# A change to a kernel

A Trainium2 kernel in raw Bass. Each change is traced through the code before it is run; then its result is given, and at the end why.

## The inputs

The reference program's inputs, by name, type and shape:

~~~text
L0_attn_x: float32 [2, 1024, 128]
L0_attn_time_decay: float32 [128]
L0_attn_time_first: float32 [128]
L0_attn_w_tk: float32 [128, 128]
L0_attn_w_tv: float32 [128, 128]
L0_attn_w_tr: float32 [128, 128]
L0_attn_w_ck: float32 [128, 512]
L0_attn_w_cv: float32 [512, 128]
L0_attn_w_cr: float32 [128, 128]
L0_attn_ln1_g: float32 [128]
L0_attn_ln1_b: float32 [128]
L0_attn_ln2_g: float32 [128]
L0_attn_ln2_b: float32 [128]
L0_attn_mix_k: float32 [1, 1, 128]
L0_attn_mix_v: float32 [1, 1, 128]
L0_attn_mix_r: float32 [1, 1, 128]
L0_attn_cmix_k: float32 [1, 1, 128]
L0_attn_cmix_r: float32 [1, 1, 128]
L0_ffn_gw1: float32 [32, 128]
L0_ffn_gb1: float32 [32]
L0_ffn_gw2: float32 [8, 32]
L0_ffn_gb2: float32 [8]
L0_ffn_qWm: float32 [128, 128]
L0_ffn_qU: float32 [8, 128, 16]
L0_ffn_qS: float32 [8, 16]
L0_ffn_qV: float32 [8, 16, 128]
L0_ffn_qb: float32 [128]
L0_ffn_kWm: float32 [128, 128]
L0_ffn_kU: float32 [8, 128, 16]
L0_ffn_kS: float32 [8, 16]
L0_ffn_kV: float32 [8, 16, 128]
L0_ffn_kb: float32 [128]
L0_ffn_vWm: float32 [128, 128]
L0_ffn_vU: float32 [8, 128, 16]
L0_ffn_vS: float32 [8, 16]
L0_ffn_vV: float32 [8, 16, 128]
L0_ffn_vb: float32 [128]
L0_ffn_oWm: float32 [128, 128]
L0_ffn_oU: float32 [8, 128, 16]
L0_ffn_oS: float32 [8, 16]
L0_ffn_oV: float32 [8, 16, 128]
L0_ffn_ob: float32 [128]
~~~

## The kernel

This version passes the check below. Parts that the changes do not touch are left out, as marked.

~~~python
import concourse.bass as bass
from concourse import mybir
from contextlib import ExitStack
B, T, C = 2, 1024, 128
P = 128
TILES = B * T // P
CHUNK = 512
CHUNKS = B * T // CHUNK
HEADS, HD = 16, 8
EXPERTS, RANK, GATE_H = 8, 16, 32
PAIRS = B * HEADS // 2
KEY_TILES = T // P
PARTS = 3
ROWS = PARTS * PARTS * HD
MAX_ROW = 96
SPLIT_STEP = 5
PROJECT_FROM = 8
LEAD = 12
A_PLACES = 33
PV_BANK, A_BANK = 4, 5
WEFF_BANKS = (5, 6, 7, 4)
QK_ORDER = [(0, 0), (0, 1), (1, 0), (1, 1), (0, 2), (0, 3), (1, 2), (1, 3)]
SETS = 4
QUARTERS, QT = 4, 256
PRODUCT_STEP = {"mean": 17, "var": 18, "cr": 22, "ck0": 23, "ck1": 25, "ck2": 26,
                "ck3": 27, "cv": 29}
SLOTS = 2 * PARTS - 1
PARTS_OUT = 16 * (PARTS + SLOTS)
EPS = 1e-5
NEG_INF = -1e38
SCALE = float(HD) ** -0.5
COLS = ["ln1_g", "ln1_b", "ln2_g", "ln2_b", "mix_k", "mix_v", "mix_r", "cmix_k", "cmix_r",
        "decay", "first", "qb", "kb", "qS", "kS", "vS", "oS"]
MATS = ["qW", "kW", "vW", "oW", "qV", "kV", "vV", "oV", "qU", "kU", "vU", "oU",
        "tk", "tv", "tr", "cr", "ck0", "ck1", "ck2", "ck3", "cv0", "cv1", "cv2", "cv3"]
MOE = 12
def build(nc, x, cols, mats, rows, gw1, gb1, gw2, gb2, out):
    F32, BF16 = mybir.dt.float32, mybir.dt.bfloat16
    ALU, ACT, AX = mybir.AluOpType, mybir.ActivationFunctionType, mybir.AxisListType
    ctx = ExitStack()
    with ctx:
        def sb(name, shape, dt=F32):
            return ctx.enter_context(nc.sbuf_tensor(name, shape, dt))
        def sem(name):
            return ctx.enter_context(nc.semaphore(name))
# ... lines 46 to 57 left out
        xnT = sb("xnT", [P, B, T])
        hT = sb("hT", [P, B, 1 + T])
        RT = sb("RT", [P, B, T])
        ident = sb("ident", [P, P])
# ... lines 62 to 84 left out
        qk_f = sb("qk_f", [P, 2, CHUNKS, CHUNK])
        parts = sb("parts", [P, 2, PARTS, CHUNKS, CHUNK], BF16)
        ctx_T, den_T = (parts[:, t, 0:2, :, :].rearrange("p i n t -> p (i n t)").bitcast(F32).rearrange(
            "p (n t) -> p n t", t=CHUNK) for t in range(2))
        V = sb("V", [P, PAIRS, KEY_TILES, 2 * HD])
        q_op = sb("q_op", [P, SETS, 2, T], BF16)
        k_op = sb("k_op", [P, SETS, 2, T], BF16)
        v_op = sb("v_op", [P, 2, KEY_TILES, 2, 32])
        probs = sb("probs", [P, 4, 2, CHUNK])
# ... lines 94 to 98 left out
        zero_rows = sb("zero_rows", [2 * KEY_TILES, P])
        max_parts = sb("max_parts", [2 * KEY_TILES, 2, PARTS, P], BF16)
        ctx_sb = sb("ctx_sb", [P, 2, CHUNK])
        q_dram = nc.dram_tensor("q_dram", [B * HEADS, PARTS, HD, T], BF16).ap()
        k_dram = nc.dram_tensor("k_dram", [B * HEADS, SLOTS, HD, T], BF16).ap()
        ctx_dram = nc.dram_tensor("ctx_dram", [PAIRS, 4, HD + 1, CHUNK], F32).ap()
        banks = ctx.enter_context(nc.psum_tensor("banks", [P, 8, CHUNK], F32))
        def col(name):
            i = COLS.index(name)
            return col_sb[:, i:i + 1]
        def mat(name):
            return mat_sb[:, MATS.index(name), :]
        centred2 = sem("centred2")
        log_var_q = sem("log_var_q")
        cr_step = sem("cr_step")
        gated = sem("gated")
        relu_ready = sem("relu_ready")
        a_read = sem("a_read")
        max_parts_ready = sem("max_parts_ready")
        ctx_copied = sem("ctx_copied")
        moe_in = sem("moe_in")
        rest_in = sem("rest_in")
        cleared = sem("cleared")
        q_split = sem("q_split")
        k_split = sem("k_split")
        k1_split = sem("k1_split")
        v_ready = sem("v_ready")
        v_set = sem("v_set")
        b_ready = sem("b_ready")
        pv_done = sem("pv_done")
        final_ready = sem("final_ready")
        out_done = sem("out_done")
        consts = sem("consts")
        mean_w_ok = sem("mean_w_ok")
        ident_ok = sem("ident_ok")
        lower_ok = sem("lower_ok")
        zeros_ok = sem("zeros_ok")
        eps_ok = sem("eps_ok")
        run_set = sem("run_set")
        rt_ready = sem("rt_ready")
        rstd_sq = sem("rstd_sq")
        var_copied = sem("var_copied")
        var2_ready = sem("var2_ready")
        rstd2_ready = sem("rstd2_ready")
        xn_ready = sem("xn_ready")
        h_hat = sem("h_hat")
        qk_ready = sem("qk_ready")
        k_part = sem("k_part")
        rows_in = sem("rows_in")
        x_transposed = sem("x_transposed")
        xob_ready = sem("xob_ready")
        max_part = sem("max_part")
        shift_diff = sem("shift_diff")
        scaled_diff = sem("scaled_diff")
        mixed = sem("mixed")
        carried = sem("carried")
        windows = sem("windows")
        run_max_ready = sem("run_max_ready")
        exponents = sem("exponents")
        log_sum = sem("log_sum")
        pp_less_k = sem("pp_less_k")
        weights_ready = sem("weights_ready")
# ... lines 161 to 174 left out
        kk_ready = sem("kk_ready")
        kvr_read = sem("kvr_read")
        gate_ready = sem("gate_ready")
        cols_in = sem("cols_in")
# ... lines 179 to 185 left out
        gate_h_ps = sem("gate_h_ps")
        gate_h_ready = sem("gate_h_ready")
        shifted_ready = sem("shifted_ready")
        gexp_ready = sem("gexp_ready")
        log_var2 = sem("log_var2")
        h_ready = sem("h_ready")
        qb_ready = sem("qb_ready")
        proj_ps = sem("proj_ps")
        less_ready = sem("less_ready")
        weff_ps = sem("weff_ps")
        w_mix_ready = sem("w_mix_ready")
        kvr_ps = sem("kvr_ps")
        decays_ready = sem("decays_ready")
        sum_ready = sem("sum_ready")
        clipped = sem("clipped")
        var2_ps = sem("var2_ps")
        ck_ps = sem("ck_ps")
        cr_ps = sem("cr_ps")
        cr_ready = sem("cr_ready")
        b_read = sem("b_read")
        den_step = sem("den_step")
        keys_cleared = sem("keys_cleared")
        ones_set = sem("ones_set")
        mean_ready = sem("mean_ready")
        summed = sem("summed")
        pooled_ready = sem("pooled_ready")
        gate_chain = sem("gate_chain")
        logits_ps = sem("logits_ps")
        gates_ready = sem("gates_ready")
        gcol_ps = sem("gcol_ps")
        sg_ready = sem("sg_ready")
        us_ready = sem("us_ready")
        weff_ready = sem("weff_ready")
        q_part = sem("q_part")
        v_ps = sem("v_ps")
        mean2_ps = sem("mean2_ps")
        cv_ps = sem("cv_ps")
        a_ready = sem("a_ready")
        half_combined = sem("half_combined")
        attn_ready = sem("attn_ready")
        final_ps = sem("final_ps")
        x_in = [sem(f"x_in{n}") for n in range(CHUNKS)]
        parts_out = [sem(f"parts_out{b}") for b in range(B)]
        op_in = [sem(f"op_in{s}") for s in range(SETS)]
# ... lines 230 to 232 left out
        attn_in = [sem(f"attn_in{n}") for n in range(CHUNKS)]
        w_mix = u_s[:, 0:3, :, :]
        less_mix = sb("less_mix", [P, 3])
        k_all, v_all, gate_all = ([t[:, n, :] for n in range(CHUNKS)] for t in (xT, sq, rstd))
        k_of, v_of, gate_of = (t[:, :, :].rearrange("p (b h) t -> p b (h t)", b=B) for t in (xT, sq, rstd))
        spare = [t[:, n, :] for t in (xc, qk_f[:, 0, :, :], qk_f[:, 1, :, :]) for n in range(CHUNKS)]
        spare += [hT[:, :, :].rearrange("p b t -> p (b t)")[:, CHUNK * n:CHUNK * (n + 1)] for n in range(CHUNKS)]
        spare += [parts[:, t, 2, 2 * n:2 * n + 2, :].rearrange("p n t -> p (n t)").bitcast(F32)
                  for t in range(2) for n in range(2)]
        (dh, mix_r, mix_k, d1, d2, d3, w1, w2, ln_s, lo_u, hi_u, lo_y, hi_y, ev, num, den,
         k_q, v_q, gate_q, x_q) = (t.rearrange("p (b t) -> p b t", b=B) for t in spare)
        mix_in = [mix_r, mix_k]
        rec = sb("rec", [P, B, QT])
        x1, sq2, xc2, rs2 = w1, d1, d2, d3
        kk = [lo_u, hi_u, lo_y, hi_y]
        ecr, gx = gate_q, rec
        run = sb("run", [P, 4, B, QT + 1])
        run_max, run_sum, run_acc, h2 = (run[:, i, :, :] for i in range(4))
        def var_sb(n):
            return RT[:, n // 2, CHUNK * (n % 2):CHUNK * (n % 2 + 1)]
        def bank(i):
            return banks[:, i, :]
        def flat(t):
            return t[:, :, :].rearrange("p b t -> p (b t)")
        def places(first, last):
            return [divmod(n, A_PLACES) for n in range(first, last)]
        def exists(it, pair, k):
            n = it * SETS + pair
            if not isinstance(n, int):
                return True
            return 1 <= n <= PAIRS if k == 2 else n < PAIRS
        def a_count(it, pair, k):
            n = it * SETS + pair
            if isinstance(n, int) and n == 0:
                return k if k < 2 else k - 1
            if isinstance(n, int) and n == PAIRS:
                return PAIRS * A_PLACES - 1
            return n * A_PLACES + k - 1
        turns, place_turns = [], []
        for t in range(SETS * KEY_TILES):
            at = A_PLACES + LEAD
            here = places(at + A_PLACES * t // KEY_TILES, at + A_PLACES * (t + 1) // KEY_TILES)
            place_turns.append(range(len(turns), len(turns) + len(here)))
            turns += here
            turns += [name for name, step in PRODUCT_STEP.items() if step == t]
        assert (len(turns) + 1) % 3 == 0
        def turn_bank(turn):
            return bank(A_BANK + (turn + A_PLACES + LEAD - 1) % 3)
        taken_by = {"mean": (centred2, 1, 1), "var": (log_var_q, 1, 1), "cr": (cr_step, 2, 1),
                    "cv": (gated, 1, 1)}
        for i in range(4):
            taken_by[f"ck{i}"] = (relu_ready, 4, i + 1)
        def wait_for_bank(pe, it, turn):
            if turn < 3:
                pe.wait_ge(a_read, a_count(it, *turns[turn]) - 1)
                return
            turn -= 3
            while isinstance(turns[turn], tuple) and not exists(it, *turns[turn]):
                turn -= 3
            if isinstance(turns[turn], tuple):
                pe.wait_ge(a_read, a_count(it, *turns[turn]) + 1)
            else:
                taken, of, n = taken_by[turns[turn]]
                pe.wait_ge(taken, it * of + n)
        def program(eng, head, rest, tail):
            head(0, 0, 0)
            with eng.Fori(0, PAIRS // SETS - 1) as it:
                for j in range(SETS):
                    rest(it * SETS + j, j, it)
                    head(it * SETS + j + 1, (j + 1) % SETS, it + (j + 1) // SETS)
            for p in range(PAIRS - SETS, PAIRS):
                rest(p, p % SETS, p // SETS)
                if p + 1 < PAIRS:
                    head(p + 1, (p + 1) % SETS, (p + 1) // SETS)
            tail()
        def first(p):
            return isinstance(p, int) and p == 0
        block = ctx.enter_context(nc.Block())
        @block.sync
        def _(sp):
            def load_pair(p, s):
                for e in range(2):
                    sp.dma_start(q_op[0:ROWS, s, e, :],
                                 bass.AP(q_dram.tensor, (p * 2 + e) * (PARTS * HD * T),
                                         [[0, PARTS], [T, PARTS * HD], [1, T]])).then_inc(op_in[s], 16)
                    sp.dma_start(k_op[0:ROWS, s, e, :],
                                 bass.AP(k_dram.tensor, (p * 2 + e) * (SLOTS * HD * T),
                                         [[HD * T, PARTS], [T, PARTS * HD], [1, T]])).then_inc(op_in[s], 16)
            def place_max(p, s):
                sp.wait_ge(max_parts_ready, p + 1)
                for i in range(PARTS):
                    sp.dma_start(q_op[MAX_ROW + i:MAX_ROW + i + 1, s, :, :],
                                 max_parts[:, s % 2, i, :]).then_inc(max_in[s % 2], 16)
            def stage_v(p, s):
                for e in range(2):
                    sp.dma_start(v_op[:, s % 2, :, e, 0:HD],
                                 V[:, bass.ds(p, 1), :, HD * e:HD * e + HD].rearrange("p o k d -> p (o k) d")
                                 ).then_inc(v_in[s % 2], 16)
            def store_ctx(p, s):
                sp.wait_ge(ctx_copied, p + 2)
                for g in range(4):
                    sp.dma_start(bass.AP(ctx_dram.tensor, (p * 4 + g) * ((HD + 1) * CHUNK),
                                         [[CHUNK, HD + 1], [1, CHUNK]]),
                                 ctx_sb[32 * g:32 * g + HD + 1, s % 2, :]).then_inc(ctx_out[s % 2], 16)
# ... lines 337 to 340 left out
            sp.dma_start(mat_sb[:, MOE:, :], mats[:, MOE:, :]).then_inc(rest_in, 16)
            sp.wait_ge(cleared, 1)
            sp.wait_ge(ones_set, 1)
            def store_parts(b, t):
                for slot in range(SLOTS if t else PARTS):
                    sp.dma_start((k_dram if t else q_dram)[b * HEADS:(b + 1) * HEADS, slot, :, :],
                                 parts[:, t, slot % PARTS, 2 * b:2 * b + 2, :].rearrange("p n t -> p (n t)")
                                 ).then_inc(parts_out[b], 16)
# ... lines 349 to 359 left out
            store_parts(1, 1)
            sp.wait_ge(v_ready, CHUNKS)
            sp.wait_ge(v_set, 2)
            stage_v(0, 0)
            place_max(0, 0)
            sp.wait_ge(parts_out[1], PARTS_OUT)
            def head(p, j, it):
                if not first(p):
                    store_ctx(p - 1, (j - 1) % SETS)
            def rest(p, j, it):
                if not isinstance(p, int) or p + 3 < PAIRS:
                    sp.wait_ge(b_ready, p * 16 + 1)
                    load_pair(p + 3, (j + 3) % SETS)
                if not isinstance(p, int) or p + 1 < PAIRS:
                    sp.wait_ge(pv_done, p * 8 + 1)
                    stage_v(p + 1, (j + 1) % SETS)
                    place_max(p + 1, (j + 1) % SETS)
            def load_contexts(b):
                for s in range(2):
                    sp.wait_ge(ctx_out[s], 64 * (PAIRS // 4) * (b + 1) + 1)
                for hs in range(2):
                    at = (b * (HEADS // 2) * 4 + hs) * (HD + 1) * CHUNK
                    head_step = 2 * (HD + 1) * CHUNK
                    sp.dma_start(den_T[:, 2 * b + hs, :], bass.AP(
                        ctx_dram.tensor, at + HD * CHUNK, [[head_step, HEADS], [0, HD], [1, CHUNK]])
                    ).then_inc(attn_in[2 * b + hs], 16)
                    sp.dma_start(ctx_T[:, 2 * b + hs, :], bass.AP(
                        ctx_dram.tensor, at, [[head_step, HEADS], [CHUNK, HD], [1, CHUNK]])
                    ).then_inc(attn_in[2 * b + hs], 16)
            def tail():
                load_contexts(0)
                store_ctx(PAIRS - 1, SETS - 1)
                load_contexts(1)
                ov = out.rearrange("b (n k p) c -> (b n) p k c", p=P, k=CHUNK // P)
                for n in range(CHUNKS):
                    sp.wait_ge(final_ready, n + 1)
                    sp.dma_start(ov[n], x_sb[:, 4 * n:4 * n + 4, :]).then_inc(out_done, 16)
                sp.wait_ge(out_done, 16 * CHUNKS)
            program(sp, head, rest, tail)
        @block.gpsimd
        def _(pool):
            g = nc.gpsimd
            g.memset(ident[:, :], 0.0).then_inc(consts, 1)
            g.memset(mean_w[:, :], 1.0 / C).then_inc(mean_w_ok, 1)
            pool.wait_ge(consts, 1)
            g.affine_select(out=ident[:, :], in_=ident[:, :], compare_op=ALU.not_equal, fill=1.0, base=0,
                            pattern=[[-1, P]], channel_multiplier=1).then_inc(ident_ok, 1)
            g.memset(lower[:, :, :], 1.0).then_inc(consts, 1)
            pool.wait_ge(consts, 2)
            g.affine_select(out=lower[:, :, :], in_=lower[:, :, :], compare_op=ALU.is_gt, fill=0.0, base=0,
                            pattern=[[1, EXPERTS], [-1, EXPERTS]], channel_multiplier=0).then_inc(lower_ok, 1)
            g.memset(zero_c[:, :], 0.0)
            g.memset(zero_rows[:, :], 0.0).then_inc(zeros_ok, 1)
            g.memset(eps_c[:, :], EPS).then_inc(eps_ok, 1)
            g.memset(hT[:, :, 0:1], 0.0)
            g.memset(run[:, 0, :, QT:QT + 1], NEG_INF)
            g.memset(run[:, 1, :, QT:QT + 1], 1.0)
            g.memset(run[:, 2:4, :, QT:QT + 1], 0.0).then_inc(run_set, 1)
            pool.nop().then_inc(rt_ready, 1)
            for s in range(2):
                g.memset(ctx_sb[:, s, 0:1], 0.0).then_inc(ctx_out[s], 1)
            g.memset(q_op[:, :, :, :], 0.0).then_inc(cleared, 1)
            g.memset(v_op[:, :, :, :, :], 0.0).then_inc(v_set, 1)
            pool.wait_ge(v_set, 1)
            g.memset(v_op[:, :, :, :, HD:HD + 1], 1.0).then_inc(v_set, 1)
            for n in range(CHUNKS):
                pool.wait_ge(rstd_sq, n + 1)
                pool.wait_ge(var_copied, n + 1)
                g.tensor_tensor(xc[:, n, :], xc[:, n, :], var_sb(n), ALU.mult).then_inc(var2_ready, 1)
            for n in range(CHUNKS):
                here = hT[:, n // 2, 1 + CHUNK * (n % 2):1 + CHUNK * (n % 2 + 1)]
                pool.wait_ge(rstd2_ready, n + 1)
                pool.wait_ge(xn_ready, n + 1)
                xn = xnT[:, n // 2, CHUNK * (n % 2):CHUNK * (n % 2 + 1)]
                g.tensor_tensor(here, xn, rstd[:, n, :], ALU.mult).then_inc(h_hat, 1)
            pool.wait_ge(zeros_ok, 1)
            zeros = zero_c[:, 0:1].to_broadcast([P, CHUNK])
            def split_k(m, n):
                pool.wait_ge(qk_ready, QK_ORDER.index((1, n)) + 1)
                kf, kr = qk_f[:, 1, n, :], res[:, 1, n, :]
                k0, k1, k2 = (parts[:, 1, i, n, :] for i in range(PARTS))
                g.tensor_tensor(k0, kf, zeros, ALU.add).then_inc(k_part, 1)
                pool.wait_ge(k_part, 3 * m + 1)
                g.tensor_tensor(kr, kf, k0, ALU.subtract).then_inc(k_part, 1)
                pool.wait_ge(k_part, 3 * m + 2)
                g.tensor_tensor(k1, kr, zeros, ALU.add).then_inc(k_part, 1)
                pool.wait_ge(k_part, 3 * m + 3)
                g.tensor_tensor(k2, kr, k1, ALU.subtract).then_inc(k_split, 1)
# ... lines 448 to 456 left out
            def split_max(p, s, it=0, pair=0):
                rows_, res_ = max_rows[:, s % 2, :], max_res[:, s % 2, :]
                m0, m1, m2 = (max_parts[:, s % 2, i, :] for i in range(PARTS))
                transposed = a_count(it, pair + 1, 2) + 1
                pool.wait_ge(a_read, transposed)
                if not (isinstance(p, int) and p < 2):
                    pool.wait_ge(b_ready, (p - 1) * 16 + 1)
                g.tensor_tensor(m0, rows_, zero_rows[:, :], ALU.add).then_inc(max_part, 1)
# ... lines 465 to 470 left out
            def less_previous(cur, prev):
                g.tensor_tensor(dh[:, :, :], cur, prev, ALU.subtract).then_inc(shift_diff, 1)
            def mix(q, i, prev):
                pool.wait_ge(scaled_diff, q * 2 + i + 1)
                g.tensor_tensor(mix_in[i][:, :, :], mix_in[i][:, :, :], prev, ALU.add).then_inc(mixed, 1)
# ... lines 476 to 531 left out
            split_max(0, 0)
            pool.wait_ge(kvr_read, 3 * CHUNKS)
            pool.wait_ge(gate_ready, CHUNKS)
            pool.wait_ge(parts_out[1], PARTS_OUT)
            def head(p, j, it):
                branch(j * KEY_TILES, it)
            def rest(p, j, it):
                for step in range(1, KEY_TILES):
                    branch(j * KEY_TILES + step, it)
                    if step == SPLIT_STEP and (not isinstance(p, int) or p + 1 < PAIRS):
                        split_max(p + 1, (j + 1) % SETS, it, j + 1)
            program(pool, head, rest, lambda: None)
        @block.scalar
        def _(act):
# ... lines 546 to 554 left out
            for n in range(CHUNKS):
                act.wait_ge(x_transposed, n + 1)
                a.copy(xT[:, n, :], bank(n)).then_inc(xT_ready, 1)
            for n in range(CHUNKS):
                act.wait_ge(centred, n + 1)
                a.activation(sq[:, n, :], xc[:, n, :], ACT.Square).then_inc(squared, 1)
            act.wait_ge(eps_ok, 1)
            for n in range(CHUNKS):
                act.wait_ge(var_ready, n + 1)
                a.activation(sq[:, n, :], bank(n), ACT.Ln, bias=eps_c[:, 0:1]).then_inc(log_var, 1)
            for n in range(CHUNKS):
                act.wait_ge(log_var, n + 1)
                a.activation(rstd[:, n, :], sq[:, n, :], ACT.Exp, scale=-0.5).then_inc(rstd_ready, 1)
            for n in range(CHUNKS):
                a.copy(var_sb(n), bank(n)).then_inc(var_copied, 1)
            for n in range(CHUNKS):
                act.wait_ge(xn_ready, n + 1)
# ... lines 572 to 574 left out
            a.activation(gate_h[:, :], banks[0:GATE_H, 4, 0:B], ACT.Relu, bias=gb1_sb[:, 0:1],
                         scale=1.0 / T).then_inc(gate_h_ready, 1)
            act.wait_ge(shifted_ready, 1)
            a.activation(gexp[:, :], logits[:, :], ACT.Exp, bias=neg_top[:, 0:1]).then_inc(gexp_ready, 1)
            for n in range(CHUNKS):
                act.wait_ge(var2_ready, n + 1)
                a.activation(xc[:, n, :], xc[:, n, :], ACT.Ln, bias=eps_c[:, 0:1]).then_inc(log_var2, 1)
                act.wait_ge(log_var2, n + 1)
                a.activation(rstd[:, n, :], xc[:, n, :], ACT.Exp, scale=-0.5).then_inc(rstd2_ready, 1)
            for n in range(CHUNKS):
                here = hT[:, n // 2, 1 + CHUNK * (n % 2):1 + CHUNK * (n % 2 + 1)]
                act.wait_ge(h_hat, n + 1)
                a.activation(here, here, ACT.Identity, bias=col("ln1_b"), scale=col("ln1_g")).then_inc(h_ready, 1)
            act.wait_ge(cols_in, 16)
            a.activation(qb_s[:, :], col("qb"), ACT.Copy, scale=SCALE).then_inc(qb_ready, 1)
            a.activation(neg_first[:, :], col("first"), ACT.Copy, scale=-1.0).then_inc(qb_ready, 1)
            act.wait_ge(qb_ready, 2)
            for m, (t, n) in enumerate(QK_ORDER):
                act.wait_ge(proj_ps, m + 1)
                a.activation(qk_f[:, t, n, :], bank(4 * t + n), ACT.Identity, bias=col("kb") if t else qb_s[:, 0:1],
                             scale=1.0 if t else SCALE).then_inc(qk_ready, 1)
            first_mix = COLS.index("mix_k")
            a.activation(less_mix[:, :], col_sb[:, first_mix:first_mix + 3], ACT.Identity, bias=1.0,
                         scale=-1.0).then_inc(less_ready, 1)
            act.wait_ge(rest_in, 16)
            act.wait_ge(weff_ps, 4)
            for i, name in enumerate("kvr"):
                a.activation(w_mix[:, i, 0, :], mat("t" + name), ACT.Copy, scale=col("mix_" + name)).then_inc(w_mix_ready, 1)
            act.wait_ge(less_ready, 1)
            for i, name in enumerate("kvr"):
                a.activation(w_mix[:, i, 1, :], mat("t" + name), ACT.Copy, scale=less_mix[:, i:i + 1]).then_inc(w_mix_ready, 1)
            for n in range(CHUNKS):
                for i, (there, func, scale) in enumerate(((k_all, ACT.Copy, 1.0), (v_all, ACT.Copy, 1.0), (gate_all, ACT.Exp, -1.0))):
                    act.wait_ge(kvr_ps, 3 * n + i + 1)
                    a.activation(there[n], bank((3 * n + i) % 4), func, scale=scale).then_inc(kvr_read, 1)
                act.wait_ge(kvr_read, 3 * n + 3)
                a.activation(gate_all[n], gate_all[n], ACT.Ln, bias=1.0).then_inc(gate_ready, 1)
            weights = ((lo_u, -1.0, 0.0), (hi_u, 1.0, 0.0), (lo_y, -1.0, col("first")), (hi_y, 1.0, neg_first[:, :]))
            def branch(t, q):
                if t == 5:
                    for i, (d, w) in enumerate(((d1, w1), (d2, w2))):
                        act.wait_ge(exponents, q * 3 + i + 1)
                        a.activation(w[:, :, :], d[:, :, :], ACT.Exp, bias=col("decay")).then_inc(decays_ready, 1)
                if t == 8:
                    act.wait_ge(sum_ready, q * 2 + 2)
                    a.activation(ln_s[:, :, :], run_sum[:, :, 0:QT], ACT.Ln).then_inc(log_sum, 1)
                if 9 <= t < 13:
                    weight, sign, bias = weights[t - 9]
                    act.wait_ge(pp_less_k, q + 1)
                    a.activation(weight[:, :, :], d3[:, :, :], ACT.Relu, scale=sign, bias=bias).then_inc(clipped, 1)
                    act.wait_ge(clipped, q * 4 + t - 8)
                    a.activation(weight[:, :, :], weight[:, :, :], ACT.Exp, scale=-1.0).then_inc(weights_ready, 1)
                if t == 14:
                    act.wait_ge(den_ready, q + 1)
                    a.activation(den[:, :, :], den[:, :, :], ACT.Ln).then_inc(log_den, 1)
                if t == 15:
                    act.wait_ge(log_both, q + 1)
                    a.activation(rec[:, :, :], den[:, :, :], ACT.Exp, scale=-1.0).then_inc(rec_ready, 1)
                if t == PRODUCT_STEP["var"]:
                    act.wait_ge(var2_ps, q + 1)
                    a.activation(flat(rs2), turn_bank(turns.index("var")), ACT.Ln, bias=eps_c[:, 0:1]).then_inc(log_var_q, 1)
                    act.wait_ge(log_var_q, q + 1)
                    a.activation(rs2[:, :, :], rs2[:, :, :], ACT.Exp, scale=-0.5).then_inc(rs2_ready, 1)
                if t == 19:
                    act.wait_ge(h2_hat, q + 1)
                    a.activation(h2[:, :, 1:], h2[:, :, 1:], ACT.Identity, bias=col("ln2_b"), scale=col("ln2_g")).then_inc(h2_ready, 1)
                if t == 20:
                    act.wait_ge(shift_diff, q + 1)
                    for i, name in enumerate(("cmix_r", "cmix_k")):
                        a.activation(mix_in[i][:, :, :], dh[:, :, :], ACT.Copy, scale=col(name)).then_inc(scaled_diff, 1)
                for i in range(4):
                    if t == PRODUCT_STEP[f"ck{i}"]:
                        act.wait_ge(ck_ps, q * 4 + i + 1)
                        a.activation(flat(kk[i]), turn_bank(turns.index(f"ck{i}")), ACT.Relu).then_inc(relu_ready, 1)
                if t == PRODUCT_STEP["cr"]:
                    act.wait_ge(cr_ps, q + 1)
                    a.activation(flat(ecr), turn_bank(turns.index("cr")), ACT.Exp, scale=-1.0).then_inc(cr_step, 1)
                if t == 24:
                    act.wait_ge(cr_step, q * 2 + 1)
                    a.activation(ecr[:, :, :], ecr[:, :, :], ACT.Ln, bias=1.0).then_inc(cr_step, 1)
                if t == 28:
                    act.wait_ge(cr_step, q * 2 + 2)
                    a.activation(ecr[:, :, :], ecr[:, :, :], ACT.Exp, scale=-1.0).then_inc(cr_ready, 1)
            def exps(p, step):
                for e in range(2):
                    act.wait_ge(b_ready, p * 16 + 2 * step + e + 1)
                    a.activation(probs[:, (2 * step + e) % 4, :, :], banks[:, 2 * e:2 * e + 2, :],
                                 ACT.Exp).then_inc(b_read, 1)
            def copy_ctx(p, s, before):
                act.wait_ge(pv_done, (p + 1) * 8)
                act.wait_ge(ctx_out[s % 2], before * 64 + 1)
                a.copy(ctx_sb[:, s % 2, :], bank(PV_BANK)).then_inc(ctx_copied, 1)
            def head(p, j, it):
                exps(p, 0)
                if not first(p):
                    copy_ctx(p - 1, (j - 1) % SETS, it * 2 + (j - 1) // 2)
                branch(j * KEY_TILES, it)
            def rest(p, j, it):
                for step in range(1, KEY_TILES):
                    exps(p, step)
                    branch(j * KEY_TILES + step, it)
            def tail():
                copy_ctx(PAIRS - 1, SETS - 1, (PAIRS - 1) // 2)
                for n in range(CHUNKS):
                    act.wait_ge(attn_in[n], 32)
                    a.activation(den_T[:, n, :], den_T[:, n, :], ACT.Ln).then_inc(den_step, 1)
                    act.wait_ge(den_step, 2 * n + 1)
                    a.activation(den_T[:, n, :], den_T[:, n, :], ACT.Exp, scale=-1.0).then_inc(den_step, 1)
            program(act, head, rest, tail)
        @block.vector
        def _(dve):
            v = nc.vector
            v.memset(k_op[:, :, :, :], 0.0).then_inc(keys_cleared, 1)
            dve.wait_ge(keys_cleared, 1)
            v.memset(k_op[MAX_ROW:MAX_ROW + PARTS, :, :, :], 1.0).then_inc(ones_set, 1)
            for n in range(CHUNKS):
                dve.wait_ge(mean_ready, n + 1)
                v.tensor_tensor(xc[:, n, :], xT[:, n, :], bank(4 + n), ALU.subtract).then_inc(centred, 1)
            for n in range(CHUNKS):
                dve.wait_ge(rstd_ready, n + 1)
                v.tensor_tensor(xnT[:, n // 2, CHUNK * (n % 2):CHUNK * (n % 2 + 1)], xc[:, n, :], rstd[:, n, :],
                                ALU.mult).then_inc(xn_ready, 1)
                dve.wait_ge(xn_ready, n + 1)
                v.reduce_sum(pool_sums[:, n:n + 1], xnT[:, n // 2, CHUNK * (n % 2):CHUNK * (n % 2 + 1)],
                             axis=AX.X).then_inc(summed, 1)
            dve.wait_ge(summed, CHUNKS)
            v.tensor_tensor(pooled[:, :], pool_sums[:, 0:CHUNKS:2], pool_sums[:, 1:CHUNKS:2], ALU.add).then_inc(pooled_ready, 1)
            chain = [0]
            def link(ins):
                ins.then_inc(gate_chain, 1)
                chain[0] += 1
                dve.wait_ge(gate_chain, chain[0])
            dve.wait_ge(logits_ps, 1)
            dve.wait_ge(small_in, 64)
            link(v.tensor_tensor(logits[:, :], banks[0:B, 4, 8:8 + EXPERTS], gb2_sb[:, :], ALU.add))
            v.tensor_reduce(neg_top[:, :], logits[:, :], axis=AX.X, op=ALU.max, negate=True).then_inc(shifted_ready, 1)
            sh = [B, EXPERTS, EXPERTS]
            of_j = logits[:, :].rearrange("b (o j) -> b o j", o=1).to_broadcast(sh)
# ... lines 713 to 737 left out
            for i, name in enumerate(("qW", "kW", "vW", "oW")):
                dve.wait_ge(weff_ps, i + 1)
                v.tensor_tensor(w_eff[:, i, :, :], bank(WEFF_BANKS[i])[:, 0:B * P].rearrange(
                    "p (b o) -> p b o", b=B), mat(name).rearrange("p (u o) -> p u o", u=1).to_broadcast([P, B, P]),
                    ALU.add).then_inc(weff_ready, 1)
            def split(m, t, n, done):
                dve.wait_ge(qk_ready, QK_ORDER.index((t, n)) + 1)
                qf, qr = qk_f[:, t, n, :], res[:, t, n, :]
                q0, q1, q2 = (parts[:, t, i, n, :] for i in range(PARTS))
                v.tensor_copy(q0, qf).then_inc(q_part, 1)
                dve.wait_ge(q_part, 3 * m + 1)
                v.tensor_tensor(qr, qf, q0, ALU.subtract).then_inc(q_part, 1)
                dve.wait_ge(q_part, 3 * m + 2)
                v.tensor_copy(q1, qr).then_inc(q_part, 1)
                dve.wait_ge(q_part, 3 * m + 3)
                v.tensor_tensor(q2, qr, q1, ALU.subtract).then_inc(done, 1)
# ... lines 754 to 758 left out
            for n in range(CHUNKS):
                dve.wait_ge(v_ps, n + 1)
                for k in range(4):
                    tc = 4 * (n % 2) + k
                    ins = v.tensor_tensor(V[:, 8 * (n // 2):8 * (n // 2) + 8, tc, :],
                                          bank(n)[:, P * k:P * k + P].rearrange("p (r w) -> p r w", w=2 * HD),
                                          vb[:, 0, :, :], ALU.add)
                ins.then_inc(v_ready, 1)
            def scan(q, out_, c0, c1, op0, op1, done):
                for b in range(B):
                    data1 = c1.to_broadcast([P, QT]) if c1 is not None and len(c1.shape) == 2 else c1[:, b, :]
                    v.tensor_tensor_scan(out_[:, b, 1:], c0[:, b, :], data1, out_[:, b, 0:1], op0, op1).then_inc(done, 1)
# ... lines 771 to 790 left out
            def read_place(it, pair, k, src):
# ... lines 792 to 794 left out
                if k == 2:
# ... lines 796 to 799 left out
                    return
                u = k if k < 2 else k - 1
                dve.wait_ge(a_ready, n + 1)
                v.tensor_reduce(neg_half[:, s, u:u + 1], src, axis=AX.X, op=ALU.max, negate=True).then_inc(a_read, 1)
                if u == 31:
                    dve.wait_ge(a_read, n + 1)
                    v.tensor_reduce(neg_max[:, s, :], neg_half[:, s, :].rearrange("p (c h) -> p c h", h=2),
                                    axis=AX.X, op=ALU.min).then_inc(half_combined, 1)
            for pair, k in places(0, A_PLACES + LEAD):
                read_place(0, pair, k, bank(A_BANK + a_count(0, pair, k) % 3))
            def one_step(t, it):
                for turn in place_turns[t]:
                    read_place(it, *turns[turn], turn_bank(turn))
                branch(t, it)
            def head(p, j, it):
                one_step(j * KEY_TILES, it)
            def rest(p, j, it):
                for step in range(1, KEY_TILES):
                    one_step(j * KEY_TILES + step, it)
            def tail():
                dve.wait_ge(xob_ready, CHUNKS)
                for b in range(B):
                    for n in (2 * b, 2 * b + 1):
                        dve.wait_ge(attn_in[n], 32)
                        dve.wait_ge(den_step, 2 * n + 2)
                        v.tensor_tensor(ctx_T[:, n, :], ctx_T[:, n, :], den_T[:, n, :], ALU.mult).then_inc(attn_ready, 1)
                    for n in (2 * b, 2 * b + 1):
                        dve.wait_ge(final_ps, n + 1)
                        here = x_sb[:, 4 * n:4 * n + 4, :].rearrange("p k c -> p (k c)")
                        v.tensor_tensor(here, here, bank(n), ALU.add).then_inc(final_ready, 1)
            program(dve, head, rest, tail)
        @block.tensor
        def _(pe):
            mm = nc.tensor.matmul
            pe.wait_ge(ident_ok, 1)
            for n in range(CHUNKS):
                pe.wait_ge(x_in[n], 16)
                for k in range(4):
                    last = nc.tensor.transpose(bank(n)[:, P * k:P * k + P], x_sb[:, 4 * n + k, :], ident[:, :])
                last.then_inc(x_transposed, 1)
            pe.wait_ge(mean_w_ok, 1)
            for n in range(CHUNKS):
                pe.wait_ge(xT_ready, n + 1)
                mm(bank(4 + n), mean_w[:, :], xT[:, n, :], start=True, stop=True).then_inc(mean_ready, 1)
            for n in range(CHUNKS):
                pe.wait_ge(squared, n + 1)
                mm(bank(n), mean_w[:, :], sq[:, n, :], start=True, stop=True).then_inc(var_ready, 1)
            pe.wait_ge(pooled_ready, 1)
            pe.wait_ge(small_in, 64)
            mm(banks[0:GATE_H, 4, 0:B], gw1_sb[:, :], pooled[:, :], start=True, stop=True).then_inc(gate_h_ps, 1)
            pe.wait_ge(gate_h_ready, 1)
            mm(banks[0:B, 4, 8:8 + EXPERTS], gate_h[:, :], gw2_sb[:, :], start=True, stop=True).then_inc(logits_ps, 1)
            pe.wait_ge(gates_ready, 1)
            mm(banks[:, 4, 16:16 + B], gates_r[:, :, :].rearrange("b e r -> b (e r)"), ident[0:B, 0:B],
               start=True, stop=True).then_inc(gcol_ps, 1)
            pe.wait_ge(moe_in, 16)
            for i, name in enumerate(("qV", "kV", "vV", "oV")):
                pe.wait_ge(us_ready, 2 * i + 2)
                mm(bank(WEFF_BANKS[i])[:, 0:B * P], mat(name),
                   u_s[:, i, :, :].rearrange("p b o -> p (b o)"), start=True, stop=True).then_inc(weff_ps, 1)
            pe.wait_ge(weff_ready, 4)
            pe.wait_ge(var_copied, CHUNKS)
            for t, n in QK_ORDER:
                mm(bank(4 * t + n), w_eff[:, t, n // 2, :], xnT[:, n // 2, CHUNK * (n % 2):CHUNK * (n % 2 + 1)],
                   start=True, stop=True).then_inc(proj_ps, 1)
            for n in range(CHUNKS):
                pe.wait_ge(qk_ready, QK_ORDER.index((0, n)) + 1)
                for k in range(4):
                    at = CHUNK * (n % 2) + P * k
                    last = mm(bank(n)[:, P * k:P * k + P], xnT[:, n // 2, at:at + P], w_eff[:, 2, n // 2, :],
                              start=True, stop=True)
                last.then_inc(v_ps, 1)
            pe.wait_ge(v_ready, CHUNKS)
            pe.wait_ge(qk_ready, 2 * CHUNKS)
            pe.wait_ge(rest_in, 16)
            pe.wait_ge(ones_set, 1)
            def fill_place(it, pair, k, dst):
                s = pair % SETS
                if k == 2:
                    pe.wait_ge(half_combined, it * SETS + pair)
                    nc.tensor.transpose(dst[0:2 * KEY_TILES, 0:P], neg_max[:, (pair + 1) % 2, :],
                                        ident[:, :]).then_inc(a_ready, 1)
                    return
                u = k if k < 2 else k - 1
                if u == 0:
                    pe.wait_ge(op_in[s], (it + pair // SETS + 1) * 64)
                e, c, h = u // 16, u // 2 % 8, u % 2
                mm(dst, q_op[0:MAX_ROW, s, e, P * c:P * c + P],
                   k_op[0:MAX_ROW, s, e, CHUNK * h:CHUNK * h + CHUNK],
                   start=True, stop=True).then_inc(a_ready, 1)
            def project(m, now):
                n, i = divmod(m, 3)
                if not now:
                    at = CHUNK * (n % 2)
                    mm(bank(m % 4), w_mix[:, i, 1, :], hT[:, n // 2, at:at + CHUNK],
                       start=False, stop=True).then_inc(kvr_ps, 1)
                    return
                if m == 0:
                    pe.wait_ge(w_mix_ready, 6)
                if i == 0:
                    pe.wait_ge(h_ready, n + 1)
                if m >= 4:
                    pe.wait_ge(kvr_read, m - 3)
                at = 1 + CHUNK * (n % 2)
                mm(bank(m % 4), w_mix[:, i, 0, :], hT[:, n // 2, at:at + CHUNK], start=True, stop=False)
            for pair, k in places(0, A_PLACES + LEAD):
                if not exists(0, pair, k):
                    continue
                n = a_count(0, pair, k)
                if n >= 3:
                    pe.wait_ge(a_read, n - 2)
                fill_place(0, pair, k, bank(A_BANK + n % 3))
                m, gap = divmod(n - PROJECT_FROM, 3)
                if 0 <= m < 3 * CHUNKS and gap < 2:
                    project(m, gap == 0)
            pe.wait_ge(kvr_read, 3 * CHUNKS)
            def fill_turn(it, turn):
                if exists(it, *turns[turn]):
                    wait_for_bank(pe, it, turn)
                    fill_place(it, *turns[turn], turn_bank(turn))
            def product(q, name):
                turn = turns.index(name)
                dst = turn_bank(turn)
                wait_for_bank(pe, q, turn)
                if name == "mean":
                    pe.wait_ge(x1_ready, q + 1)
                    mm(dst, mean_w[:, :], flat(x1), start=True, stop=True).then_inc(mean2_ps, 1)
                elif name == "var":
                    pe.wait_ge(squared2, q + 1)
                    mm(dst, mean_w[:, :], flat(sq2), start=True, stop=True).then_inc(var2_ps, 1)
                elif name == "cr":
                    pe.wait_ge(mixed, q * 2 + 1)
                    mm(dst, mat("cr"), flat(mix_in[0]), start=True, stop=True).then_inc(cr_ps, 1)
                elif name == "cv":
                    for i in range(4):
                        pe.wait_ge(kk_ready, q * 4 + i + 1)
                        last = mm(dst, mat(f"cv{i}"), flat(kk[i]), start=(i == 0), stop=(i == 3))
                    last.then_inc(cv_ps, 1)
                else:
                    pe.wait_ge(mixed, q * 2 + 2)
                    mm(dst, mat(name), flat(mix_in[1]), start=True, stop=True).then_inc(ck_ps, 1)
            def scores(p, s, step, e):
                if not (first(p) and step == 0):
                    pe.wait_ge(b_read, p * 16 + 2 * step + e - 1)
                for h in range(2):
                    last = mm(bank(2 * e + h), k_op[0:MAX_ROW + PARTS, s, e, P * step:P * step + P],
                              q_op[0:MAX_ROW + PARTS, s, e, CHUNK * h:CHUNK * h + CHUNK], start=True, stop=True)
                last.then_inc(b_ready, 1)
            def values(p, s, step):
                pe.wait_ge(b_read, p * 16 + 2 * step + 2)
                for e in range(2):
                    for h in range(2):
                        g = 32 * (2 * e + h)
                        last = mm(banks[g:g + 32, PV_BANK, :], v_op[:, s % 2, step, e, :],
                                  probs[:, (2 * step + e) % 4, h, :], start=(step == 0), stop=(step == KEY_TILES - 1))
                last.then_inc(pv_done, 1)
            def one_step(p, j, it, step):
# ... lines 957 to 959 left out
                if step == 0:
                    pe.wait_ge(max_in[j % 2], (it * 2 + j // 2 + 1) * 16 * PARTS)
                scores(p, j, step, 0)
                fill_turn(it, todo[1])
# ... lines 964 to 972 left out
                for turn in todo[3:]:
                    fill_turn(it, turn)
                for name, at in PRODUCT_STEP.items():
                    if at == t:
                        product(it, name)
            def head(p, j, it):
                one_step(p, j, it, 0)
            def rest(p, j, it):
                for step in range(1, KEY_TILES):
                    one_step(p, j, it, step)
# ... lines 983 to 997 left out
def kernel(**inputs):
# ... lines 999 to 1001 left out
    def arr(name):
        return np.asarray(inputs[name])
    a, f = "L0_attn_", "L0_ffn_"
    col_of = {n: arr(a + n).reshape(C) for n in COLS[:9]}
    col_of.update(decay=arr(a + "time_decay"), first=arr(a + "time_first"), qb=arr(f + "qb"), kb=arr(f + "kb"))
# ... lines 1007 to 1028 left out
    args = [nc.dram_tensor(n, v.shape, mybir.dt.from_np(v.dtype), kind="ExternalInput").ap()
            for n, v in arrays.items()]
    out = nc.dram_tensor("out_0_dram", (B, T, C), mybir.dt.float32, kind="ExternalOutput").ap()
# ... lines 1032 to 1035 left out
~~~

## The check

Each version is built for the chip and then run in the instruction-level simulator with its race detector on. The run must end, and the outputs must be finite and agree with the reference within bounds. A version can fail by a data race, a semaphore race, a deadlock, NaN or inf, wrong values, a read of memory that it has not written, or a refusal by the build. The simulator fills memory that was never written with NaN and refuses most reads of bytes that still belong to an earlier tile. The race detector takes semaphore waits and drains, with what follows from them, as order. Queue order serves between TensorE's matmuls and transposes, except in the row-tile case below; on another engine it does not order a compute instruction's write after an earlier compute instruction's read, whatever the distance. It also counts as data races, when nothing orders them, two engines on one PSUM bank and 32-partition quadrant, reads included; two matmuls from different row tiles of one tiling mode into one bank and quadrant; and two Pool instructions in which different Q7 cores both read or both write the same 16 partitions, the cores being counted from each operand's start partition. A wait on an engine's compute instruction covers its earlier compute instructions. Most reads of SBUF or PSUM bytes last written under another tensor's name are refused, padding included.

## Change 1, to the kernel above

~~~diff
--- before.py
+++ after.py
@@ -14,7 +14,7 @@
 ROWS = PARTS * PARTS * HD
 MAX_ROW = 96
 SPLIT_STEP = 5
-PROJECT_FROM = 8
+PROJECT_EARLY, PROJECT_FROM, PROJECT_GAP = 6, 12, 5
 LEAD = 12
 A_PLACES = 33
 PV_BANK, A_BANK = 4, 5
@@ -119,6 +119,7 @@
         moe_in = sem("moe_in")
         rest_in = sem("rest_in")
         cleared = sem("cleared")
+        ones_set = sem("ones_set")
         q_split = sem("q_split")
         k_split = sem("k_split")
         k1_split = sem("k1_split")
@@ -136,6 +137,7 @@
         eps_ok = sem("eps_ok")
         run_set = sem("run_set")
         rt_ready = sem("rt_ready")
+        keys_cleared = sem("keys_cleared")
         rstd_sq = sem("rstd_sq")
         var_copied = sem("var_copied")
         var2_ready = sem("var2_ready")
@@ -204,8 +206,6 @@
         cr_ready = sem("cr_ready")
         b_read = sem("b_read")
         den_step = sem("den_step")
-        keys_cleared = sem("keys_cleared")
-        ones_set = sem("ones_set")
         mean_ready = sem("mean_ready")
         summed = sem("summed")
         pooled_ready = sem("pooled_ready")
@@ -252,6 +252,8 @@
             return RT[:, n // 2, CHUNK * (n % 2):CHUNK * (n % 2 + 1)]
         def bank(i):
             return banks[:, i, :]
+        def project_bank(m):
+            return bank(4 + m if m < 4 else m % 4)
         def flat(t):
             return t[:, :, :].rearrange("p b t -> p (b t)")
         def places(first, last):
@@ -419,6 +421,10 @@
             for s in range(2):
                 g.memset(ctx_sb[:, s, 0:1], 0.0).then_inc(ctx_out[s], 1)
             g.memset(q_op[:, :, :, :], 0.0).then_inc(cleared, 1)
+            pool.wait_ge(cleared, 1)
+            pool.wait_ge(keys_cleared, 1)
+            g.memset(k_op[MAX_ROW:MAX_ROW + PARTS, :, :, :], 1.0).then_inc(ones_set, 1)
+            pool.wait_ge(ones_set, 1)
             g.memset(v_op[:, :, :, :, :], 0.0).then_inc(v_set, 1)
             pool.wait_ge(v_set, 1)
             g.memset(v_op[:, :, :, :, HD:HD + 1], 1.0).then_inc(v_set, 1)
@@ -606,7 +612,7 @@
             for n in range(CHUNKS):
                 for i, (there, func, scale) in enumerate(((k_all, ACT.Copy, 1.0), (v_all, ACT.Copy, 1.0), (gate_all, ACT.Exp, -1.0))):
                     act.wait_ge(kvr_ps, 3 * n + i + 1)
-                    a.activation(there[n], bank((3 * n + i) % 4), func, scale=scale).then_inc(kvr_read, 1)
+                    a.activation(there[n], project_bank(3 * n + i), func, scale=scale).then_inc(kvr_read, 1)
                 act.wait_ge(kvr_read, 3 * n + 3)
                 a.activation(gate_all[n], gate_all[n], ACT.Ln, bias=1.0).then_inc(gate_ready, 1)
             weights = ((lo_u, -1.0, 0.0), (hi_u, 1.0, 0.0), (lo_y, -1.0, col("first")), (hi_y, 1.0, neg_first[:, :]))
@@ -685,8 +691,6 @@
         def _(dve):
             v = nc.vector
             v.memset(k_op[:, :, :, :], 0.0).then_inc(keys_cleared, 1)
-            dve.wait_ge(keys_cleared, 1)
-            v.memset(k_op[MAX_ROW:MAX_ROW + PARTS, :, :, :], 1.0).then_inc(ones_set, 1)
             for n in range(CHUNKS):
                 dve.wait_ge(mean_ready, n + 1)
                 v.tensor_tensor(xc[:, n, :], xT[:, n, :], bank(4 + n), ALU.subtract).then_inc(centred, 1)
@@ -869,7 +873,6 @@
                     last = mm(bank(n)[:, P * k:P * k + P], xnT[:, n // 2, at:at + P], w_eff[:, 2, n // 2, :],
                               start=True, stop=True)
                 last.then_inc(v_ps, 1)
-            pe.wait_ge(v_ready, CHUNKS)
             pe.wait_ge(qk_ready, 2 * CHUNKS)
             pe.wait_ge(rest_in, 16)
             pe.wait_ge(ones_set, 1)
@@ -891,17 +894,24 @@
                 n, i = divmod(m, 3)
                 if not now:
                     at = CHUNK * (n % 2)
-                    mm(bank(m % 4), w_mix[:, i, 1, :], hT[:, n // 2, at:at + CHUNK],
+                    mm(project_bank(m), w_mix[:, i, 1, :], hT[:, n // 2, at:at + CHUNK],
                        start=False, stop=True).then_inc(kvr_ps, 1)
                     return
                 if m == 0:
                     pe.wait_ge(w_mix_ready, 6)
                 if i == 0:
                     pe.wait_ge(h_ready, n + 1)
-                if m >= 4:
+                if 4 <= m < 8:
+                    pe.wait_ge(v_ready, m - 3)
+                if m >= 8:
                     pe.wait_ge(kvr_read, m - 3)
                 at = 1 + CHUNK * (n % 2)
-                mm(bank(m % 4), w_mix[:, i, 0, :], hT[:, n // 2, at:at + CHUNK], start=True, stop=False)
+                mm(project_bank(m), w_mix[:, i, 0, :], hT[:, n // 2, at:at + CHUNK], start=True, stop=False)
+            for m in range(PROJECT_EARLY):
+                project(m, True)
+                project(m, False)
+            pe.wait_ge(kvr_read, 4)
+            pe.wait_ge(v_ready, CHUNKS)
             for pair, k in places(0, A_PLACES + LEAD):
                 if not exists(0, pair, k):
                     continue
@@ -909,9 +919,9 @@
                 if n >= 3:
                     pe.wait_ge(a_read, n - 2)
                 fill_place(0, pair, k, bank(A_BANK + n % 3))
-                m, gap = divmod(n - PROJECT_FROM, 3)
-                if 0 <= m < 3 * CHUNKS and gap < 2:
-                    project(m, gap == 0)
+                m, gap = divmod(n - PROJECT_FROM, PROJECT_GAP)
+                if m >= 0 and m + PROJECT_EARLY < 3 * CHUNKS and gap < 2:
+                    project(m + PROJECT_EARLY, gap == 0)
             pe.wait_ge(kvr_read, 3 * CHUNKS)
             def fill_turn(it, turn):
                 if exists(it, *turns[turn]):
~~~

### Trace

1. The hunks.
- Constants: `PROJECT_EARLY, PROJECT_FROM, PROJECT_GAP = 6, 12, 5`.
- Three hunks move the declarations of `ones_set` and `keys_cleared`.
- New `project_bank(m)`: banks 4..7 for m = 0..3, bank m % 4 for m = 4..11.
- Pool: the ones memset of `k_op[96:99]` moves here, with three waits around it.
- ACT: the k/v/gate evacuation reads `project_bank(3 * n + i)`.
- DVE: loses `dve.wait_ge(keys_cleared, 1)` and the ones memset.
- PE: `v_ready` wait moved; `project` gets new banks and waits; six projections run before the place loop, six inside it.

2. Declarations. Each name is declared once, ahead of the engine blocks. The semaphore count is unchanged.

3. The Pool memset `g.memset(k_op[MAX_ROW:MAX_ROW + PARTS, :, :, :], 1.0)`. The operand is SBUF, bf16, partitions 96..98; the Trainium skill, "GPSIMD Engine Reference", lists memset among Pool's operations and bars only PSUM. Is the write ordered after DVE's zeroing of all of `k_op`? `pool.wait_ge(keys_cleared, 1)` orders it, and `keys_cleared` rides on DVE's first instruction, which waits on nothing, so no cycle forms. Later users: `sp.wait_ge(ones_set, 1)` and `pe.wait_ge(ones_set, 1)` both stay. `ones_set` is incremented once, to 1.

4. Its Pool neighbours. Counted from the start partition 96, core 0 writes partitions 96..98, while in a full 128-partition memset core 6 writes 96..111. The check counts that as a race unless the two are ordered. Before it: `pool.wait_ge(cleared, 1)` waits on the `q_op` memset and so covers all earlier Pool instructions. After it: `pool.wait_ge(ones_set, 1)` precedes the `v_op` memset, and all later Pool work sits behind that wait. Both sides are fenced.

5. The removed DVE wait. It ordered DVE's zeroing before later DVE work. No printed DVE instruction touches `k_op` again. The DMAs of `load_pair` write `k_op[0:72]`; SP's wait on `ones_set` follows Pool's wait on `keys_cleared`, so the chain zeroing → ones → SP still holds.

6. Early projections m = 0..3 into banks 4..7. Who last used those banks? ACT's `qk_f` activations read `bank(4 * t + n)`, banks 4..7 for t = 1. `pe.wait_ge(qk_ready, 2 * CHUNKS)` = 8 covers all eight. DVE's reads of `WEFF_BANKS` (5, 6, 7, 4) are covered by `pe.wait_ge(weff_ready, 4)`. Each bank gets `start=True` then `start=False` back to back over all 512 columns, so the sum is right. Inputs: `w_mix_ready` ≥ 6 at m = 0, `h_ready` ≥ 1 at m = 0 and ≥ 2 at m = 3. ACT issues those six writes after `rest_in` and `weff_ps` ≥ 4, the last three also after `less_ready`, none of which need a later PE instruction.

7. Early m = 4, 5 into banks 0, 1. These hold the V products that DVE reads as `bank(n)`, incrementing `v_ready` on the last of four reads. m = 4 waits `v_ready` ≥ 1 (bank 0 read), m = 5 waits ≥ 2 (bank 1 read). Meanwhile DVE reads banks 2, 3, ACT reads 4..7, PE writes 0, 1: three engines on disjoint banks. ACT then reads bank 0 after `kvr_ps` ≥ 5, which follows `v_ready` ≥ 1, so ACT and DVE do not meet there. From PE, DVE's V loop needs only `v_ps`, issued before the projections; the DVE splits ahead of it (lines 754 to 758, left out) are defined to wait on `qk_ready` and `q_part`.

8. Handing banks 4..6 to the places. `pe.wait_ge(kvr_read, 4)` covers ACT's reads of m = 0..3, banks 4, 5, 6, 7. The place banks are `A_BANK + n % 3` = 5, 6, 7, and `PV_BANK` is 4; all are free at that point. DVE's place reads wait on `a_ready`, which PE raises after that wait, so DVE reads follow ACT reads on banks 5..7. Can ACT reach 4? It needs `kvr_ps` ≥ 4, plus its own `kvr_read` ≥ 3 before the Ln; both are met by the early projections.

9. Projections in the loop. `places(0, 45)`: pair 0, k = 0..32 without k = 2 gives n = 0..31; pair 1, k = 0..11 gives n = 32..43. With `divmod(n - 12, 5)`: n = 11 gives m = −1, skipped. n = 12, 13 → projection 6; 17, 18 → 7; 22, 23 → 8; 27, 28 → 9; 32, 33 → 10; 37, 38 → 11; n = 42, 43 give 6 + 6 = 12, refused by `< 3 * CHUNKS`. All twelve complete in order, so `kvr_ps` reaches 12 and `pe.wait_ge(kvr_read, 3 * CHUNKS)` can be met. Banks: 6 → 2, 7 → 3, 8 → 0, 9 → 1, 10 → 2, 11 → 3. m = 6, 7 wait `v_ready` ≥ 3, 4. m = 8 waits `kvr_read` ≥ 5, the read of m = 4 in bank 0; m = 11 waits ≥ 8, the read of m = 7 in bank 3. The place matmul between the two halves lands in banks 5..7, so its `first_mm` clears no bits of the open group; the Trainium skill, "PSUM — Partial Sum Buffer", limits the zero region to the bank written.

10. ACT now writes `k_all`, `v_all`, `gate_all` (`xT`, `sq`, `rstd`) earlier: before, behind `op_in[0]` ≥ 64; now, for m ≤ 5, without it. Who still reads those bytes? `xT`: PE's mean matmuls and DVE's centring, both ordered before `xn_ready` and the gate chain. `sq`: PE's var matmul and ACT's Exp, covered through `rstd_ready`. `rstd[:, n]`: Pool's product, covered by `act.wait_ge(h_hat, n + 1)`. The splits use `res`, whose definition is left out (lines 94 to 98). If it aliased `xT` or `sq`, ordering against DVE's splits is in question: ACT's copy of m = 0 follows only `qk_ready` ≥ 8, not `q_split` or `k_split`. `res` is indexed `[:, t, n, :]` with two values of t, 16 KiB a partition, twice the size of `xT`; the printed lines show no alias, and no finding rests on it.

11. `w_mix` overlays `u_s`, guarded by the unchanged `act.wait_ge(weff_ps, 4)`. `hT` is reused as spare only after `pool.wait_ge(kvr_read, 3 * CHUNKS)` in the printed Pool code. Each of `kvr_ps`, `kvr_read`, `v_ready` has one incrementing engine, so every threshold names one increment.

12. Weighing. No printed line gives a race, a cycle or a wrong sum. The riskiest new accesses are PE's first place write into bank 5 after ACT's read of projection 1, closed by `pe.wait_ge(kvr_read, 4)`, and the Pool memset at partition 96, closed by the waits on `cleared` and `ones_set`. The residual risk is the unseen `res` of step 10, a possible race only. The forecast is a pass.

Verdict before the run: it passes the check (chance of passing: 72 in 100).

### Result

The version passed the check.

## Why change 1 passed

A near version failed with a data race:

~~~text
RaceCondition: Serialization hazard (Pool instruction with Q7 core 6 writing SBUF partitions 96-111 then Pool instruction with Q7 core 0 writing SBUF partitions 96-111): the earlier instruction is Pool instruction #20 and engine Pool is only synchronized with Pool instructions through #9 when the current instruction issues; two Q7 cores both reading, or both writing, the same 16 SBUF partitions at the same time can corrupt data and hang the Pool engine (seen on trn2 hardware). Make the Pool engine wait for the earlier instruction's completion before it issues the current one.
Earlier instruction:
[cut]
~~~

From that version to this one (the hunks that bear on the fault; 7 others are left out):

~~~diff
--- before.py
+++ after.py
@@ -420,6 +422,8 @@
                 g.memset(ctx_sb[:, s, 0:1], 0.0).then_inc(ctx_out[s], 1)
             g.memset(q_op[:, :, :, :], 0.0).then_inc(cleared, 1)
+            pool.wait_ge(cleared, 1)
             pool.wait_ge(keys_cleared, 1)
             g.memset(k_op[MAX_ROW:MAX_ROW + PARTS, :, :, :], 1.0).then_inc(ones_set, 1)
+            pool.wait_ge(ones_set, 1)
             g.memset(v_op[:, :, :, :, :], 0.0).then_inc(v_set, 1)
             pool.wait_ge(v_set, 1)
~~~

The moved `g.memset(k_op[MAX_ROW:MAX_ROW + PARTS, :, :, :], 1.0)` is the weakest place. It starts at partition 96, so core 0 writes the group 96-111, which core 6 writes in any Pool write starting at partition 0 over 128 partitions. The rule comes from the check and the message: different Q7 cores writing the same 16 partitions need a completion wait between the instructions, whatever tensors they touch. The Trainium skill, "GPSIMD Engine Reference", agrees that consecutive Pool instructions are no barrier between cores.

The near version had only `pool.wait_ge(keys_cleared, 1)`, a wait on DVE that orders no Pool work. Its message has core 6 (#20), then core 0, with Pool synchronized through #9. The earlier one is likely the `q_op` memset and the later the ones memset. `pool.wait_ge(cleared, 1)` closes that pair and covers the earlier Pool instructions. `pool.wait_ge(ones_set, 1)` fences the `v_op` memset from the other side; no run of a version lacking only that wait is shown. Before the change the ones memset ran on DVE, where Q7 cores play no part.

The new bank use holds through `qk_ready` ≥ 8, `v_ready` ≥ m − 3 for m = 4..7, `kvr_read` ≥ m − 3 for m ≥ 8 and `pe.wait_ge(kvr_read, 4)`. The pass settles nothing about the chip.

The trace in hindsight. Step 4 decided it: core 0 against core 6 on partitions 96-111, fenced by the waits on `cleared` and `ones_set`, the pair of cores that the near version's message names. Step 8 opens with false words: it hands "banks 4..6" to the places, but with `A_BANK` = 5 the place banks are 5, 6, 7, as the step itself goes on to say; its conclusion stands. The recount of step 9 holds: n = 0..31 and 32..43, projections 6..11 at n = 12, 17, 22, 27, 32, 37, banks 2, 3, 0, 1, 2, 3. Steps 7 and 10 rested on left-out lines: the split calls and the definition of `res`. The pass settles, for the simulator, the doubt of step 10 that the earlier ACT writes to `xT` or `sq` race with the splits.

To carry over. When a write that starts at a partition other than 0 is moved to the Pool queue, count its Q7 cores from that start and check that Pool waits on the completion of its own neighbouring instructions, or drains, both before and after it; a wait on another engine's semaphore orders the data but not the cores, unless that engine had itself waited for the earlier Pool instruction.
